# A change to a kernel

A Trainium2 kernel in raw Bass. Each change is traced through the code before it is run; then its result is given, and at the end why.

## The reference

~~~python
import numpy as np
import jax
import jax.numpy as jnp
def _softmax(x, axis=-1):
    return jax.nn.softmax(x, axis=axis)
def _gelu(x):
    return jax.nn.gelu(x, approximate=True)
def _silu(x):
    return jax.nn.silu(x)
def _sigmoid(x):
    return jax.nn.sigmoid(x)
def _layernorm(x, axis=-1, eps=1e-05):
    m = jnp.mean(x, axis=axis, keepdims=True)
    v = jnp.var(x, axis=axis, keepdims=True)
    return (x - m) / jnp.sqrt(v + eps)
def _scatter_add(tgt, idx, src, axis=0):
    return tgt.at[idx].add(src)
def _segment_sum(src, seg, n):
    return jax.ops.segment_sum(src, seg, n)
kernel_name = 'mk_adaln_d1_jaxref_r8_cde214'
def setup_inputs(seed: int=0):
    np.random.seed(seed)
    _w = jnp.asarray
    def _L0_attn_setup():
        import math
        import jax, jax.numpy as jnp
        import numpy as np
        N_HEADS = 16
        D_EMBED = 128
        key = jax.random.key(seed)
        ks = jax.random.split(key, 5)
        b, l, d = (2, 256, D_EMBED)
        return {'x': jax.random.normal(ks[0], (b, l, d), dtype=jnp.float32), 'w_in': jax.random.normal(ks[1], (3 * d, d), dtype=jnp.float32) * 0.02, 'b_in': jax.random.normal(ks[2], (3 * d,), dtype=jnp.float32) * 0.02, 'w_out': jax.random.normal(ks[3], (d, d), dtype=jnp.float32) * 0.02, 'b_out': jax.random.normal(ks[4], (d,), dtype=jnp.float32) * 0.02}
    _L0_attn_in = _L0_attn_setup()
    def _L0_ffn_setup():
        import jax, jax.numpy as jnp
        import numpy as np
        B, S, D, E, F = (2, 256, 128, 14, 256)
        key = jax.random.key(seed)
        k = jax.random.split(key, 4)
        h = jax.random.normal(k[0], (B, S, D), dtype=jnp.float32)
        router_w = jax.random.normal(k[1], (D, E), dtype=jnp.float32) * 0.02
        w1 = jax.random.uniform(k[2], (E, D, F), dtype=jnp.float32, minval=-1.0, maxval=1.0) * float(np.sqrt(6.0 / D))
        w2 = jax.random.uniform(k[3], (E, F, D), dtype=jnp.float32, minval=-1.0, maxval=1.0) * float(np.sqrt(6.0 / F))
        b1 = jnp.zeros((E, F), dtype=jnp.float32)
        b2 = jnp.zeros((E, D), dtype=jnp.float32)
        return {'h': h, 'router_w': router_w, 'w1': w1, 'b1': b1, 'w2': w2, 'b2': b2}
    _L0_ffn_in = _L0_ffn_setup()
    _L0_c = _w((lambda *s: np.random.randn(*s).astype(np.float32) * 0.05)(32, 128))
    _L0_wmod = _w((lambda *s: np.random.randn(*s).astype(np.float32) * 0.05)(128, 6 * 128) * 128 ** (-0.5))
    _d = {'L0_attn_x': _L0_attn_in['x'], 'L0_attn_w_in': _L0_attn_in['w_in'], 'L0_attn_b_in': _L0_attn_in['b_in'], 'L0_attn_w_out': _L0_attn_in['w_out'], 'L0_attn_b_out': _L0_attn_in['b_out'], 'L0_ffn_router_w': _L0_ffn_in['router_w'], 'L0_ffn_w1': _L0_ffn_in['w1'], 'L0_ffn_b1': _L0_ffn_in['b1'], 'L0_ffn_w2': _L0_ffn_in['w2'], 'L0_ffn_b2': _L0_ffn_in['b2'], 'L0_c': _L0_c, 'L0_wmod': _L0_wmod}
    _x0 = _d['L0_attn_x']
    _d['L0_attn_x'] = jax.random.normal(jax.random.fold_in(jax.random.key(seed), 1), (32, 256, 128), dtype=_x0.dtype)
    del _x0
    return _d
def reference(L0_attn_x, L0_attn_w_in, L0_attn_b_in, L0_attn_w_out, L0_attn_b_out, L0_ffn_router_w, L0_ffn_w1, L0_ffn_b1, L0_ffn_w2, L0_ffn_b2, L0_c, L0_wmod):
    def _L0_attn_ref(x, w_in, b_in, w_out, b_out):
        import math
        import jax, jax.numpy as jnp
        import numpy as np
        N_HEADS = 16
        D_EMBED = 128
        b, l, d = x.shape
        h = N_HEADS
        scale = 1.0 / math.sqrt(d // h)
        x_proj = (x @ w_in.T + b_in).reshape(b, l, h, -1)
        q, k, v = jnp.split(x_proj, 3, axis=-1)
        att = jnp.einsum('blhd,bmhd->blmh', q, k) * scale
        att = jax.nn.softmax(att, axis=2)
        opt = jnp.einsum('blmh,blhd->blhd', att, v).reshape(b, l, d)
        return opt @ w_out.T + b_out
    def _L0_ffn_ref(h, router_w, w1, b1, w2, b2):
        import jax, jax.numpy as jnp
        import numpy as np
        B, S, D, E, F = (2, 256, 128, 14, 256)
        Bb, Ss, Dd = h.shape
        x = h.reshape(-1, Dd)
        logits = x @ router_w
        assignments = jnp.argmax(logits, axis=-1)
        probs = jax.nn.softmax(logits, axis=-1)
        weights = jnp.take_along_axis(probs, assignments[:, None], axis=1)[:, 0]
        hid = jnp.einsum('nd,edf->nef', x, w1) + b1
        hid = jax.nn.gelu(hid, approximate=False)
        all_out = jnp.einsum('nef,efd->ned', hid, w2) + b2
        sel = jnp.take_along_axis(all_out, assignments[:, None, None], axis=1)[:, 0, :]
        moe_out = (sel * weights[:, None]).reshape(Bb, Ss, Dd)
        return moe_out
    x = L0_attn_x
    mod = (_silu(L0_c) @ L0_wmod).reshape(L0_c.shape[0], 6, 1, -1)
    sa, ca, ga, sb, cb, gb = (mod[:, 0], mod[:, 1], mod[:, 2], mod[:, 3], mod[:, 4], mod[:, 5])
    ga = (2 * (ga >= 0) - 1) * jnp.maximum(jnp.abs(ga), 0.25)
    gb = (2 * (gb >= 0) - 1) * jnp.maximum(jnp.abs(gb), 0.25)
    h = _layernorm(x, axis=-1) * (1 + ca) + sa
    x = x + ga * _L0_attn_ref(h, L0_attn_w_in, L0_attn_b_in, L0_attn_w_out, L0_attn_b_out)
    h = _layernorm(x, axis=-1) * (1 + cb) + sb
    x = x + gb * _L0_ffn_ref(h, L0_ffn_router_w, L0_ffn_w1, L0_ffn_b1, L0_ffn_w2, L0_ffn_b2)
    return x
_drawn_inputs = setup_inputs
def setup_inputs(seed=0):
    import zlib
    import numpy as np
    out = dict(_drawn_inputs(seed))
    spreads = {'L0_ffn_b1': (0.0, 2.0), 'L0_ffn_b2': (0.0, 2.0)}
    factors = {'L0_attn_w_in': 4.175, 'L0_attn_b_in': 8.0, 'L0_attn_w_out': 4.152, 'L0_attn_b_out': 8.0}
    for name, (base, spread) in spreads.items():
        noise = np.random.default_rng([zlib.crc32(name.encode()), seed]).standard_normal(out[name].shape)
        drawn = base * np.exp(spread * noise) if base else spread * noise
        out[name] = jnp.asarray(drawn.astype(out[name].dtype))
    for name, factor in factors.items():
        out[name] = (out[name] * factor).astype(out[name].dtype)
    return out
~~~

## The kernel

This version passes the check below. Parts that the changes do not touch are left out, as marked.

~~~python
from contextlib import ExitStack
import concourse.bass as bass
from concourse import mybir
from concourse.alu_op_type import AluOpType as ALU
F32 = mybir.dt.float32
BF16 = mybir.dt.bfloat16
I32 = mybir.dt.int32
ACT = mybir.ActivationFunctionType
AX_X = mybir.AxisListType.X
ds = bass.ds
P = 128
D = 128
B = 32
L = 256
LT = L // P
T = B * LT
NTOK = B * L
H = 16
DH = D // H
E = 14
# ... lines 21 to 28 left out
Q_PART = [0, 1, 2, 0, 1, 0]
K_PART = [0, 0, 0, 1, 1, 2]
COMBOS = len(Q_PART)
ROWS = 8
ROOM = NTOK + P
# ... lines 34 to 43 stand in the diff
MAP_AT = EARLY_AT - 7
PRIMED = 4
FIRST = 2
# ... lines 47 to 52 stand in the diff
X_CHUNKS = [(0, 1), (1, 2), (2, 4), (4, 8)] + [(8 + 2 * n, 10 + 2 * n) for n in range(X_LATE)]
# ... lines 54 to 56 left out
def need(eng, sem, value):
    if isinstance(value, int) and value <= 0:
        return
    eng.wait_ge(sem, value)
class Steps:
    def __init__(self, eng, sem, held):
        self.eng, self.sem, self.held, self.n = eng, sem, held, 0
    def then(self, ins):
        self.after(self.did(ins))
    def did(self, ins):
        self.n += 1
        ins.then_inc(self.sem, 1)
        return self.n
    def after(self, n, plain=False):
        self.eng.wait_ge(self.sem, n)
        if plain:
            self.plain()
    def plain(self):
        self.eng.sem_inc(self.held, 1)
# ... lines 76 to 88 left out
class Group:
# ... lines 90 to 93 left out
    def at(self, b):
        first = self.tiles.start + LT * self.batches.index(b)
# ... lines 96 to 98 left out
PAIRED = 14
GROUPS = B - PAIRED
RING_MOD = 8
RING_ROWS = 6
# ... lines 103 to 108 left out
    return Group(b.n - 2 * PAIRED - 2 + PAIRED - 1) if b.n >= 2 * PAIRED + 2 else None
def leaving(b):
    late = b.n - 2 * PAIRED - 2
    return (b.n - 5,) if late < 0 else (b.n - 5 + late, b.n - 4 + late)
PADS = [(0, 6), (6, 8), (8, 10), (10, 12), (12, 14), (14, E + 1)]
def over_batches(iteration, drain):
    for k in range(B):
        iteration(Batch(k))
    drain()
def in_range(j):
    return 0 <= j < NT
def over_tiles(step, begin, lag):
# ... lines 121 to 132 stand in the diff
        def ps(name, shape, dt=F32):
            return ctx.enter_context(nc.psum_tensor(name, shape, dt))
        def sem(name):
            return ctx.enter_context(nc.semaphore(name))
# ... lines 137 to 142 left out
        table = dram("table", (PAD_AT + ROOM, ROW))
        x_tiles = x.rearrange("b (t p) d -> p (b t) d", p=P)
        out_rows = out.rearrange("b l d -> (b l) d")
        ident_s = sb("ident_s", [P, P])
        before_s = sb("before_s", [P, P], BF16)
        before_f = sb("before_f", [P, P])
        ones_s = sb("ones_s", [P, P], BF16)
# ... lines 150 to 160 left out
        expert_s = sb("expert_s", [P, 3, E])
# ... lines 162 to 171 left out
        scale_a = sb("scale_a", [P, B])
        minus_half = sb("minus_half", [P, 2 * LT])
        eps_s = sb("eps_s", [P, 2 * LT])
        table_first = sb("table_first", [P, 6])
        pad_tile = sb("pad_tile", [P, ROW])
        x_s = sb("x_s", [P, T, D])
        out_room = sb("out_room", [P, SLOTS, D])
        q_stack = [sb(f"q_stack{p}", [P, HALF, L], BF16) for p in range(2)]
        k_stack = [sb(f"k_stack{p}", [P, HALF, L], BF16) for p in range(2)]
# ... lines 181 to 205 left out
        first = sb("first", [P, 2 * LT, E])
# ... lines 207 to 212 left out
        next_row = sb("next_row", [P, E])
        token_id = sb("token_id", [P, LT], I32)
# ... lines 215 to 228 stand in the diff
        early_k = sb("early_k", [EARLY, 2, E])
# ... lines 230 to 239 stand in the diff
        hid = sb("hid", [P, BUFS, FH, P])
        y_biased_s = sb("y_biased_s", [P, 2, D])
        y_gated_s = sb("y_gated_s", [P, 2, D])
        out_s = [out_room[:, s, :] for s in range(SLOTS)]
        scores = ps("scores", [P, RING, 1024])
        side_a = ps("side_a", [P, 512])
        side_b = ps("side_b", [P, 512])
# ... lines 247 to 252 left out
        rank_p = side_b[:, L + 32:L + 32 + (2 * LT + 1) * E].rearrange("p (t e) -> p t e", e=E)
# ... lines 254 to 261 stand in the diff
        w_qk_loaded = sem("w_qk_loaded")
        w_in_loaded = sem("w_in_loaded")
# ... lines 264 to 281 left out
        mod_taken = sem("mod_taken")
        mod_ready = sem("mod_ready")
        mod_stored = sem("mod_stored")
        mod_b_loaded = [sem(f"mod_b_loaded{r}") for r in range(RING_MOD)]
        pad_set = sem("pad_set")
        pad_stored = sem("pad_stored")
        dve_steps = sem("dve_steps")
        pool_steps = sem("pool_steps")
        dve_held = sem("dve_held")
        sp_held = sem("sp_held")
# ... lines 292 to 329 left out
        counted = sem("counted")
# ... lines 331 to 337 left out
        early_known = sem("early_known")
# ... lines 339 to 344 stand in the diff
        w1_ready = sem("w1_ready")
# ... lines 346 to 348 left out
        y_biased = sem("y_biased")
# ... lines 350 to 356 stand in the diff
        LOADS_MOE = 3 * E // 2
        block = ctx.enter_context(nc.Block())
        def load_many(eng, row, at, n, low, high):
            return nc.values_load_multi_w_load_instructions(
                row[0:1, ds(at, n)], (eng.engine,), min_val=low, max_val=high,
                skip_runtime_bounds_check_because="counts and experts are bounded by the shapes")[1]
# ... lines 363 to 374 left out
        def load_stacks_by(eng, p, sides):
            for side in sides:
                to, part_of = ((q_stack, Q_PART), (k_stack, K_PART))[side]
# ... lines 378 to 381 left out
        def _(sp):
# ... lines 383 to 390 left out
            sp.dma_start(w_out_s[:, :], w_out).then_inc(w_in_loaded, 16)
            sp.dma_start(b_out_s[:, :], b_out.broadcast_to([B, D])).then_inc(w_in_loaded, 16)
            sp.dma_start(router_s[:, :], router_w).then_inc(w_in_loaded, 16)
# ... lines 394 to 398 left out
                             parts[:, p].rearrange("r q s t -> r (q s) t")).then_inc(parts_stored, 16)
            def parts_landed(b):
                sp.wait_ge(parts_stored, 16 * b.n + 16)
                steps.plain()
            def pad_front(n):
# ... lines 404 to 410 stand in the diff
            sp.dma_start(parts_dram[0, 0].rearrange("s r t -> r s t"), parts[:, 0, 0]).then_inc(parts_stored, 16)
# ... lines 412 to 442 left out
            def iteration(b):
# ... lines 444 to 463 left out
                if b.n == 0:
                    sp.wait_ge(bias_stored, 16)
                    sp.dma_start(bias_rows[:, :, :].rearrange("r b d -> r (b d)"), bias_dram).then_inc(bias_loaded, 16)
                load_late(b)
                if b.n + 1 < len(PADS):
                    pad_front(b.n + 1)
                if b.ago(-2).there():
# ... lines 471 to 489 stand in the diff
            pool.memset(ones_s[:, :], 1.0).then_inc(consts_set, 1)
# ... lines 491 to 498 stand in the diff
# ... lines 499 to 532 left out
            def modulate2(b):
                pool.wait_ge(xhat2_ready, b.done())
                steps.then(pool.tensor_tensor(h_scaled[:, :, :], xhat2[:, :, :], mod_row(b, MOD_SCALE), ALU.mult))
                pool.tensor_tensor(rows[b.slot(RING_ROWS)][:, :, H2:H2 + D], h_scaled[:, :, :], mod_row(b, MOD_SHIFT),
                                   ALU.add).then_inc(h2_ready, 1)
            def weigh_rows(b):
                g = group_of(b.n)
                pool.wait_ge(weighed, g.n + 1)
                r, at = b.slot(RING_ROWS), g.at(b.n)
                steps.then(pool.tensor_scalar(rows[r][:, :, ID:ROW].bitcast(I32), token_id[:, :].rearrange("p (t o) -> p t o", o=1),
                                              L * b.n + L, None, ALU.add))
                pool.tensor_tensor(rows[r][:, :, GW:GW + D], mod_row(b, MOD_GB), per_row(weight[g.n % 2][:, at]),
                                   ALU.mult).then_inc(weighted, 1)
            def scatter(b, tiles):
                g = group_of(b.n)
                r, at = b.slot(RING_ROWS), g.at(b.n)
                if b.n == 0:
                    pool.wait_ge(pad_stored, 16 * len(PADS))
                pool.wait_ge(placed, g.n + 1)
                if b.n < B - LATE:
                    pool.wait_ge(weighted, b.done())
# ... lines 554 to 566 left out
            def iteration(b):
# ... lines 568 to 577 left out
                for n in leaving(b):
                    if n >= 0:
# ... lines 580 to 585 stand in the diff
                    if n >= 0:
                        scatter(Batch(n), range(1) if n == B - LATE - 1 else range(LT))
            def drain():
# ... lines 589 to 598 left out
# ... lines 599 to 610 stand in the diff
            act.dma_start(ident_s[:, :], ident).then_inc(w_qk_loaded, 16)
# ... lines 612 to 631 left out
            def iteration(b):
# ... lines 633 to 667 left out
            act.dma_start(b_v_s[:, :], b_v.rearrange("o d -> d o")).then_inc(w_in_loaded, 16)
# ... lines 669 to 674 stand in the diff
            act.wait_ge(b_taken, 1)
            act.wait_ge(first_q_done, 1)
            act.activation(first[0][:, 0, :], first_qk[0], ACT.Identity, bias=b_qk_s[:, 1, 0:1]).then_inc(first_high, 1)
            act.wait_ge(qk_done, 1)
            act.activation(first[1][:, 0, :], first_qk[1], ACT.Identity, bias=b_qk_s[:, 1, 1:2]).then_inc(first_high, 1)
            act.wait_ge(first_rest, 1)
            act.copy(first[0][:, 1, :], rest[:, 0, :]).then_inc(first_middle, 1)
            act.wait_ge(qk_ready, 1)
            act.copy(first[1][:, 1, :], rest[:, 1, :]).then_inc(first_middle, 1)
# ... lines 684 to 691 left out
        def _(pe):
# ... lines 693 to 821 left out
            experts = []
# ... lines 823 to 832 stand in the diff
                need(pe, x_t_ready, j - 1)
                pe.transpose(turned[s % 2], rows_in[s][:, H2:H2 + D], ident_s[:, :]).then_inc(x_turned, 1)
# ... lines 835 to 849 left out
            def tile(j, s, turn):
# ... lines 851 to 859 stand in the diff
# ... lines 860 to 908 left out
        def _(dve):
# ... lines 910 to 1024 left out
                step["first"] = steps.did(dve.scalar_tensor_tensor(out=first[:, g.tiles, :], in0=below[:, g.tiles, :], scalar=0.0,
                                                    in1=per_tile(g, expert_s[:, 0, :]), op0=ALU.is_ge, op1=ALU.mult))
# ... lines 1027 to 1029 left out
            def mark(g):
                steps.after(step["rank"])
                need(dve, ranked, g.n)
                dve.tensor_tensor(one_hot[:, g.tiles, :], first[:, g.tiles, :], bcast(rank_top[:, g.tiles]), ALU.is_equal).then_inc(hot_ready, 1)
            def find_place(g):
                dve.wait_ge(ranked, g.n + 1)
                step["place"] = steps.did(dve.tensor_tensor(place[:, 0, g.tiles, :], rank_p[:, g.tiles, :],
                                                            per_tile(g, next_row[:, :]), ALU.add))
# ... lines 1038 to 1043 stand in the diff
                steps.after(step["own"])
                dve.tensor_reduce(place_i[g.n % RING_ROWS][:, g.tiles], place[:, 1, g.tiles, :], AX_X, ALU.max).then_inc(placed, 1)
# ... lines 1046 to 1052 left out
            def weigh_rows(b):
                g = group_of(b.n)
                r, at = b.slot(RING_ROWS), g.at(b.n)
# ... lines 1056 to 1136 left out
            def prepare_below():
# ... lines 1138 to 1140 left out
                dve.tensor_tensor(below_it[:, :, :], of_e, than_e, ALU.is_gt)
# ... lines 1142 to 1148 stand in the diff
                dve.tensor_scalar(partition[:, 1:2], partition[:, 0:1], float(L), None, ALU.add)
                steps.then(dve.tensor_scalar(first_row_of[:, :], expert_s[0:NT, 2, :], float(P), None, ALU.add))
            n_full, n_below, n_upto, n_rest, n_taken = (early_f[:, k, :] for k in range(5))
# ... lines 1152 to 1159 left out
            def early_below():
                steps.after(step["early"])
                each = n_full.rearrange("p (o e) -> p o e", o=1).broadcast_to([NT, E, E])
# ... lines 1163 to 1194 left out
            def iteration(b):
# ... lines 1196 to 1300 left out
                if tail.there():
# ... lines 1302 to 1314 stand in the diff
                steps.then(dve.tensor_tensor(tiles_below[:, :, :], below_it[:, :, :], each, ALU.mult))
                steps.then(dve.tensor_reduce(n_below, tiles_below[:, :, :], AX_X, ALU.add))
# ... lines 1317 to 1343 stand in the diff
                dve.tensor_copy(w1_e[:, j % BUFS, :], w1x_s[:, ds(experts[j], 1), :].rearrange("p o f -> p (o f)")).then_inc(w1_ready, 1)
            def bias_y(n):
                k = n % SLOTS
# ... lines 1347 to 1354 stand in the diff
                dve.tensor_tensor(y_gated_s[:, k % 2, :], y_biased_s[:, k % 2, :], rows_in[k][:, GW:GW + D],
                                  ALU.mult).then_inc(y_gated, 1)
# ... lines 1357 to 1373 stand in the diff
# ... lines 1374 to 1377 left out
                else:
# ... lines 1379 to 1382 left out
                    if in_range(n):
# ... lines 1384 to 1389 stand in the diff
                    map_columns()
            def drain():
# ... lines 1392 to 1445 left out
# ... lines 1446 to 1457 stand in the diff
    b_in = inp["L0_attn_b_in"].reshape(H, 3, DH)
# ... lines 1459 to 1464 stand in the diff
# ... lines 1465 to 1476 left out
# ... lines 1477 to 1482 stand in the diff
# ... lines 1483 to 1496 left out
~~~

## The check

Each version is built for the chip and then run in the instruction-level simulator with its race detector on. The run must end, and the outputs must be finite and agree with the reference within bounds. A version can fail by a data race, a semaphore race, a deadlock, NaN or inf, wrong values, a read of memory that it has not written, or a refusal by the build. The simulator fills memory that was never written with NaN and refuses most reads of bytes that still belong to an earlier tile.

## Change 1, to the kernel above

~~~diff
--- before.py
+++ after.py
@@ -34,10 +34,13 @@
 PAD_AT = E * ROOM
 H2, X2, GW, ID = 0, D, 2 * D, 3 * D
 ROW = 3 * D + 1
-NO_TOKEN = float(1 << 20)
+OUT = D + 1
 SLOTS = 16
 NT = T + E - 1
 TURNS = NT // SLOTS
+WHOLE = T - (E - 1)
+SHARED = NT - WHOLE
+PACKED = T - WHOLE
 EARLY = 12
 EARLY_AT = 24
 EARLY_STEP = 2
@@ -47,6 +50,8 @@
 LATE = 3
 AT_W1, AT_W2, AT_OUT = 2, 4, 5
 MAP_TURNED = 9
+SHARED_AT = 16
+SHARED_TURNED = SHARED_AT + 15
 BUFS = 4
 W1X = F + FH
 X_LATE = 12
@@ -121,12 +126,15 @@
     for j in range(begin, NT + lag):
         step(j, j % SLOTS, j // SLOTS)
 def map_reload(j):
-    return EARLY <= j < NT and (j - EARLY) % SLOTS == 0
+    return {EARLY: SLOTS, EARLY + SLOTS: SLOTS, EARLY + 2 * SLOTS: WHOLE - EARLY - 2 * SLOTS,
+            WHOLE: SLOTS, WHOLE + SLOTS: NT - WHOLE - SLOTS}.get(j, 0)
+def merged_by(slot):
+    return slot - WHOLE + E
 def early_slots(b):
     first = EARLY_STEP * (b.n - EARLY_AT)
     return range(first, first + EARLY_STEP) if 0 <= first < EARLY else ()
 def build_adaln_attention_moe(nc, x, w_qkv, b_qk, b_v, w_out, b_out, router_w, w1x, w2, b2, c_t, wmod,
-                              ident, before, expert_row, first_row, tile_numbers, token_numbers, out):
+                              ident, before, expert_row, first_row, tile_numbers, shared_numbers, token_numbers, out):
     with ExitStack() as ctx:
         def sb(name, shape, dt=F32):
             return ctx.enter_context(nc.sbuf_tensor(name, shape, dt))
@@ -215,14 +223,27 @@
         count_f = sb("count_f", [P, 8, E])
         count_i = sb("count_i", [P, 2, E], I32)
         tile_no = sb("tile_no", [NT, 2])
+        shared_no = sb("shared_no", [SHARED, 6])
         x_room = x_s[:, :, :].rearrange("p t d -> p (t d)")
         in_expert = sb("in_expert", [NT, 3, E])
         below_it = sb("below_it", [NT, E, E])
         tiles_below = sb("tiles_below", [NT, E, E])
         sums_of = sb("sums_of", [NT, 4, E])
-        map_p = sb("map_p", [NT, 4, E])
-        map_f = sb("map_f", [NT, 7])
-        overlap = sb("overlap", [NT, NT], BF16)
+        map_p = sb("map_p", [NT, 2, E])
+        map_f = sb("map_f", [NT, 4])
+        rest_i = sb("rest_i", [SHARED, 4, E], I32)
+        rest_f = sb("rest_f", [SHARED, 4, E])
+        spans = sb("spans", [SHARED, E])
+        bounds = sb("bounds", [SHARED, 2, 2, E])
+        in_span = sb("in_span", [SHARED, 3, 2, E])
+        starts = sb("starts", [SHARED, 2, 2, E])
+        shared_of = sb("shared_of", [SHARED, 6, 2, E])
+        shared_p = sb("shared_p", [SHARED, 6, 2 * E])
+        shared_f = sb("shared_f", [SHARED, 2, 6])
+        edges = sb("edges", [SHARED, 2, SHARED], BF16)
+        from_low = sb("from_low", [P, SHARED])
+        mine = sb("mine", [P, SHARED], I32)
+        packed = sb("packed", [P, PACKED, OUT], I32)
         first_row_of = sb("first_row_of", [NT, E])
         early_i = sb("early_i", [NT, 2, E], I32)
         early_f = sb("early_f", [NT, 5, E])
@@ -230,10 +251,10 @@
         early_col = sb("early_col", [EARLY, 4])
         early_out = sb("early_out", [EARLY, 2], I32)
         partition = sb("partition", [P, 2])
-        mask_i = sb("mask_i", [P, NT], I32)
-        ids_s = sb("ids_s", [P, SLOTS], I32)
         expert_now = sb("expert_now", [1, (TURNS + 1) * SLOTS], I32)
         tile_row = sb("tile_row", [1, (TURNS + 1) * SLOTS], I32)
+        end_row = sb("end_row", [1, E], I32)
+        packed_now = sb("packed_now", [1, 2 * SLOTS], I32)
         rows_in = [x_room[:, s * ROW:s * ROW + ROW] for s in range(SLOTS)]
         x_t = sb("x_t", [P, BUFS, P])
         w1_e = sb("w1_e", [P, BUFS, W1X])
@@ -254,8 +275,9 @@
         first_qk = [scores[:, 2, 512:512 + L], scores[:, 1, 0:L]]
         hidden = [scores[:, 2, m * 512:m * 512 + F] for m in range(2)]
         expert_out = [scores[:, 0, m * 512:m * 512 + D] for m in range(2)]
-        map_out = [side_a[0:1, n * NT:n * NT + NT] for n in range(2)]
-        mask_p = side_a[:, L:L + NT]
+        map_out = [side_a[0:1, n * NT:n * NT + WHOLE - EARLY] for n in range(2)]
+        shared_out = [side_b[0:1, n * SHARED:n * SHARED + SHARED] for n in range(3)]
+        edges_p = side_b[:, L:L + 2 * SHARED].rearrange("p (k v) -> p k v", k=2)
         turned = [scores[:, 1, m * 512:m * 512 + P] for m in range(2)]
         c_loaded = sem("c_loaded")
         wmod_loaded = sem("wmod_loaded")
@@ -339,6 +361,7 @@
         map_set = sem("map_set")
         map_turned = sem("map_turned")
         map_ready = sem("map_ready")
+        merged = sem("merged")
         rows_loaded = [sem(f"rows_loaded{s}") for s in range(SLOTS)]
         x_turned = sem("x_turned")
         x_t_ready = sem("x_t_ready")
@@ -350,7 +373,7 @@
         y_gated = sem("y_gated")
         out_ready = sem("out_ready")
         out_stored = [sem(f"out_stored{s}") for s in range(SLOTS)]
-        LOADS_IN = 9
+        LOADS_IN = 10
         SETS = 4
         LOADS_STACK = 2 * COMBOS
         LOADS_QK = 2
@@ -404,7 +427,7 @@
                 first, end = PADS[n]
                 sp.dma_start(table.rearrange("(e r) c -> r e c", r=ROOM)[0:P, first:end, :],
                              pad_tile[:, :].rearrange("p (o c) -> p o c", o=1).broadcast_to([P, end - first, ROW])).then_inc(pad_stored, 16)
-            sp.wait_ge(pad_set, 2)
+            sp.wait_ge(pad_set, 1)
             pad_front(0)
             sp.wait_ge(stacks_set, 4)
             sp.wait_ge(first_q_ready, 1)
@@ -471,19 +494,30 @@
                     parts_landed(b.ago(-2))
                     sp.wait_ge(scored, PAIRS * b.n + PAIRS)
                     load_stacks_by(sp, b.slot(2), (0, 1))
-            over_batches(iteration, lambda: None)
+            def fill_ends():
+                sp.wait_ge(pad_stored, 16 * len(PADS))
+                sp.wait_ge(map_set, 1)
+                for end in load_many(sp, end_row, 0, E, 0, PAD_AT):
+                    sp.dma_start(table[ds(end, P), :], pad_tile[:, :]).then_inc(pad_stored, 16)
+            over_batches(iteration, fill_ends)
             sp.wait_ge(map_ready, 1)
             rows_of = [None] * EARLY
             for r in range(RING_ROWS):
                 sp.wait_ge(scattered[r], 16 * LT * len(range(r, B, RING_ROWS)))
             def load(j, s, turn):
+                if j == WHOLE:
+                    sp.wait_ge(map_ready, 2)
+                    sp.wait_ge(pad_stored, 16 * (len(PADS) + E))
                 if map_reload(j):
-                    rows_of.extend(load_many(sp, tile_row, j, min(SLOTS, NT - j), 0, PAD_AT))
-                need(sp, out_stored[s], 16 * turn)
+                    rows_of.extend(load_many(sp, tile_row, j, map_reload(j), 0, PAD_AT))
+                if j - SLOTS < WHOLE:
+                    need(sp, out_stored[s], 16 * turn)
+                else:
+                    sp.wait_ge(merged, j - SLOTS - WHOLE + 1)
                 sp.dma_start(rows_in[s][:, :], table[ds(rows_of[j], P), :]).then_inc(rows_loaded[s], 16)
             over_tiles(load, EARLY, 0)
             for s in range(SLOTS):
-                sp.wait_ge(out_stored[s], 16 * len(range(s, NT, SLOTS)))
+                sp.wait_ge(out_stored[s], 16 * len(range(s, T, SLOTS)))
         @block.gpsimd
         def _(pool):
             steps = Steps(pool, pool_steps, pool_held)
@@ -491,8 +525,7 @@
             pool.memset(minus_half[:, :], -0.5).then_inc(consts_set, 1)
             pool.memset(eps_s[:, :], EPS).then_inc(consts_set, 1)
             pool.memset(one_hot[:, :, :], 0.0).then_inc(consts_set, 1)
-            pool.memset(pad_tile[:, 0:ID], 0.0).then_inc(pad_set, 1)
-            pool.memset(pad_tile[:, ID:ROW].bitcast(I32), int(NO_TOKEN)).then_inc(pad_set, 1)
+            pool.memset(pad_tile[:, :], 0.0).then_inc(pad_set, 1)
             for stack in (q_stack[1], k_stack[1]):
                 pool.memset(stack[:, :, :].bitcast(F32), 0.0).then_inc(stacks_set, 1)
             pool.wait_ge(consts_set, SETS)
@@ -580,6 +613,8 @@
                         weigh_rows(Batch(n))
                 if b.ago(-3).there():
                     normalise_x(b.ago(-3))
+                if b.n == 0:
+                    pool.memset(packed[:, :, :], 0).then_inc(pad_set, 1)
                 for s in early_slots(b):
                     pool.wait_ge(rows_loaded[s], 16)
                 for n in leaving(b):
@@ -599,12 +634,17 @@
                 store(1, 1, 0)
                 scatter(last, range(LT))
             def store(j, s, turn):
-                pool.wait_ge(out_ready, j + 1)
-                ids = rows_in[s][:, ID:ROW].bitcast(I32) if j < EARLY else ids_s[:, s:s + 1]
+                if j < WHOLE:
+                    pool.wait_ge(out_ready, j + 1)
+                    ids, rows_of_it = rows_in[s][:, ID:ROW].bitcast(I32), out_s[s][:, :]
+                else:
+                    pool.wait_ge(merged, merged_by(j))
+                    ids, rows_of_it = packed[:, j - WHOLE, D:OUT], packed[:, j - WHOLE, 0:D].bitcast(F32)
                 pool.indirect_dma_start(out_rows, bass.IndirectOffsetOnAxis(ap=ids, axis=0),
-                                        out_s[s][:, :], None, bounds_check=NTOK - 1, oob_is_err=False).then_inc(out_stored[s], 16)
+                                        rows_of_it, None).then_inc(out_stored[s], 16)
             over_batches(iteration, drain)
-            over_tiles(store, FIRST, 0)
+            for j in range(FIRST, T):
+                store(j, j % SLOTS, j // SLOTS)
         @block.scalar
         def _(act):
             act.dma_start(wmod_s[:, 0:2 * D], wmod[:, 0:2 * D]).then_inc(wmod_loaded, 16)
@@ -669,6 +709,7 @@
             act.dma_start(before_f[:, :], before).then_inc(w_in_loaded, 16)
             act.dma_start(expert_s[:, :, :], expert_row.broadcast_to([P, 3 * E])).then_inc(w_in_loaded, 16)
             act.dma_start(tile_no[:, :], tile_numbers).then_inc(w_in_loaded, 16)
+            act.dma_start(shared_no[:, :], shared_numbers).then_inc(w_in_loaded, 16)
             act.dma_start(token_id[:, :], token_numbers).then_inc(w_in_loaded, 16)
             act.dma_start(next_row[:, :], first_row.broadcast_to([P, E])).then_inc(w_in_loaded, 16)
             first = [parts[:, 0, side, :, :] for side in range(2)]
@@ -823,10 +864,16 @@
             def load_experts(at, n):
                 experts.extend(load_many(pe, expert_now, at, n, 0, E - 1))
             def turn_map():
-                pe.wait_ge(map_set, 1)
-                for n in range(2):
-                    pe.matmul(map_out[n], map_f[:, 4 + n:5 + n], ident_s[0:NT, 0:NT], start=True, stop=True)
-                pe.matmul(mask_p, ones_s[0:NT, :], overlap[:, :], start=True, stop=True).then_inc(map_turned, 1)
+                pe.wait_ge(map_set, 2)
+                for n, column in enumerate((0, 2)):
+                    last = pe.matmul(map_out[n], map_f[0:WHOLE - EARLY, column:column + 1], ident_s[0:WHOLE - EARLY, 0:WHOLE - EARLY],
+                                     start=True, stop=True)
+                last.then_inc(map_turned, 1)
+            def turn_shared():
+                pe.wait_ge(map_set, 3)
+                for n in range(3):
+                    pe.matmul(shared_out[n], shared_f[:, 1, n:n + 1], ident_s[0:SHARED, 0:SHARED], start=True, stop=True)
+                pe.matmul(edges_p, ones_s[0:SHARED, :], edges[:, :, :], start=True, stop=True).then_inc(map_turned, 1)
             def turn_tile(j):
                 s = j % SLOTS
                 pe.wait_ge(rows_loaded[s], 16 * (j // SLOTS) + 16)
@@ -851,9 +898,13 @@
                 if map_reload(j):
                     if j == EARLY:
                         pe.wait_ge(map_ready, 1)
-                    load_experts(j, min(SLOTS, NT - j))
+                    if j == WHOLE:
+                        pe.wait_ge(map_ready, 2)
+                    load_experts(j, map_reload(j))
                 if j == MAP_TURNED:
                     turn_map()
+                if j == SHARED_TURNED:
+                    turn_shared()
                 if in_range(j):
                     turn_tile(j)
                 if PRIMED <= j - AT_W1 < NT:
@@ -1038,6 +1089,9 @@
             def count_rows(g):
                 steps.after(step["place"])
                 dve.tensor_tensor(next_row[:, :], next_row[:, :], rank_p[:, 2 * LT, :], ALU.add).then_inc(counted, 1)
+            def note_ends():
+                dve.wait_ge(counted, GROUPS)
+                dve.tensor_copy(end_row[:, :], next_row[0:1, :]).then_inc(map_set, 1)
             def own_place(g):
                 step["own"] = steps.did(dve.tensor_tensor(place[:, 1, g.tiles, :], place[:, 0, g.tiles, :], one_hot[:, g.tiles, :], ALU.mult))
             def note_place(g):
@@ -1142,7 +1196,10 @@
                 for v in (expert_now, tile_row):
                     steps.then(dve.memset(v[:, :], 0))
             def prepare_map():
-                dve.memset(sums_of[:, 0, :], 1.0)
+                dve.memset(shared_of[:, 2, 0, :], 0.0)
+                dve.memset(shared_of[:, 5, :, :], 1.0)
+                for k in range(2):
+                    dve.tensor_copy(shared_of[:, 0, k, :], expert_s[0:SHARED, 1, :])
                 steps.then(dve.tensor_copy(sums_of[:, 1, :], expert_s[0:NT, 1, :]))
                 dve.tensor_copy(partition[:, 0:1], token_id[:, 0:1])
             def prepare_rows():
@@ -1302,13 +1359,14 @@
                     weigh_values(tail)
                 if norm.there():
                     take_logits(norm)
-            experts = []
+            experts, packed_at = [], []
             def load_experts(at, n):
                 experts.extend(load_many(dve, expert_now, at, n, 0, E - 1))
+            def load_packed(at, n):
+                packed_at.extend(load_many(dve, packed_now, at, n, 0, PACKED - 1))
             def map_counts():
                 dve.wait_ge(counted, GROUPS)
-                steps.then(dve.scalar_tensor_tensor(out=early_i[:, 0, :], in0=next_row[0:NT, :], scalar=float(P - 1), in1=sums_of[:, 3, :],
-                                                    op0=ALU.add, op1=ALU.subtract))
+                steps.then(dve.tensor_tensor(early_i[:, 0, :], next_row[0:NT, :], sums_of[:, 3, :], ALU.subtract))
                 steps.then(dve.tensor_scalar(early_i[:, 1, :], early_i[:, 0, :], P.bit_length() - 1, None, ALU.arith_shift_right))
                 steps.then(dve.tensor_copy(n_full, early_i[:, 1, :]))
                 each = n_full.rearrange("p (o e) -> p o e", o=1).broadcast_to([NT, E, E])
@@ -1317,27 +1375,106 @@
                 step["map"] = steps.did(dve.tensor_tensor(n_upto, n_below, n_full, ALU.add))
             def map_rows():
                 steps.after(step["map"])
-                dve.scalar_tensor_tensor(out=sums_of[:, 2, :], in0=n_upto, scalar=-float(P), in1=next_row[0:NT, :],
+                dve.scalar_tensor_tensor(out=sums_of[:, 2, :], in0=n_below, scalar=-float(P), in1=sums_of[:, 3, :],
                                          op0=ALU.mult, op1=ALU.add)
                 tile = tile_no[:, 1:2].rearrange("p (a o) -> p a o", o=1).broadcast_to([NT, 2, E])
                 steps.then(dve.tensor_tensor(in_expert[:, 0:2, :], tile, early_f[:, 1:3, :], ALU.is_ge))
                 steps.then(dve.tensor_tensor(in_expert[:, 2, :], in_expert[:, 0, :], in_expert[:, 1, :], ALU.subtract))
-                steps.then(dve.tensor_tensor(map_p[:, :, :], in_expert[:, 2:3, :].broadcast_to([NT, 4, E]), sums_of[:, :, :], ALU.mult))
-                step["map"] = steps.did(dve.tensor_reduce(map_f[:, 0:4], map_p[:, :, :], AX_X, ALU.add))
+                steps.then(dve.tensor_tensor(map_p[:, :, :], in_expert[:, 2:3, :].broadcast_to([NT, 2, E]), sums_of[:, 1:3, :], ALU.mult))
+                step["map"] = steps.did(dve.tensor_reduce(map_f[:, 0:2], map_p[:, :, :], AX_X, ALU.add))
             def map_columns():
                 steps.after(step["map"])
-                dve.tensor_copy(map_f[:, 4:5], map_f[:, 1:2])
-                steps.then(dve.scalar_tensor_tensor(out=map_f[:, 5:6], in0=map_f[:, 0:1], scalar=tile_no[:, 0:1], in1=map_f[:, 2:3],
-                                                    op0=ALU.mult, op1=ALU.add))
-                steps.then(dve.scalar_tensor_tensor(out=map_f[:, 6:7], in0=map_f[:, 3:4], scalar=-float(PAD_AT), in1=map_f[:, 5:6],
-                                                    op0=ALU.add, op1=ALU.subtract))
-                dve.tensor_scalar(overlap[:, :], ident_s[0:NT, 0:NT], map_f[:, 6:7], 0.0, ALU.mult, ALU.max).then_inc(map_set, 1)
+                dve.tensor_tensor(map_f[:, 2:3], map_f[:, 1:2], tile_no[:, 0:1], ALU.add).then_inc(map_set, 1)
             def take_map():
                 dve.wait_ge(map_turned, 1)
-                dve.tensor_copy(expert_now[:, EARLY:NT], map_out[0][:, 0:NT - EARLY])
-                dve.tensor_scalar(tile_row[:, EARLY:NT], map_out[1][:, 0:NT - EARLY], float(PAD_AT), None, ALU.add)
-                dve.tensor_scalar(mask_i[:, :], mask_p, partition[:, 1:2], NO_TOKEN, ALU.is_gt, ALU.mult).then_inc(map_ready, 1)
+                dve.tensor_copy(expert_now[:, EARLY:WHOLE], map_out[0])
+                dve.tensor_scalar(tile_row[:, EARLY:WHOLE], map_out[1], float(PAD_AT), None, ALU.add).then_inc(map_ready, 1)
                 dve.wait_ge(map_ready, 1)
+                steps.plain()
+            i_rest, i_places, i_above, i_tiles = (rest_i[:, k, :] for k in range(4))
+            f_rest, f_places, f_above, f_tiles = (rest_f[:, k, :] for k in range(4))
+            full_s, below_s, upto_s = (early_f[0:SHARED, k, :] for k in range(3))
+            n_all = early_f[0:SHARED, 2, E - 1:E]
+            def summed_below(to, v):
+                each = v.rearrange("p (o e) -> p o e", o=1).broadcast_to([SHARED, E, E])
+                steps.then(dve.tensor_tensor(tiles_below[0:SHARED, :, :], below_it[0:SHARED, :, :], each, ALU.mult))
+                step["shared"] = steps.did(dve.tensor_reduce(to, tiles_below[0:SHARED, :, :], AX_X, ALU.add))
+            def shared_rest():
+                dve.tensor_copy(bounds[:, :, 0, :], early_f[0:SHARED, 1:3, :])
+                step["shared"] = steps.did(dve.tensor_scalar(i_rest, early_i[0:SHARED, 0, :], P - 1, None, ALU.bitwise_and))
+            def shared_rest_f():
+                steps.after(step["shared"])
+                step["shared"] = steps.did(dve.tensor_copy(f_rest, i_rest))
+            def shared_places():
+                steps.after(step["shared"])
+                summed_below(f_places, f_rest)
+            def shared_places_i():
+                steps.after(step["shared"])
+                step["shared"] = steps.did(dve.tensor_copy(i_places, f_places))
+            def shared_split():
+                steps.after(step["shared"])
+                dve.tensor_scalar(i_above, i_places, P - 1, None, ALU.bitwise_and)
+                step["shared"] = steps.did(dve.tensor_scalar(i_tiles, i_places, P.bit_length() - 1, None, ALU.arith_shift_right))
+            def shared_split_f():
+                steps.after(step["shared"])
+                step["shared"] = steps.did(dve.tensor_copy(rest_f[:, 2:4, :], rest_i[:, 2:4, :]))
+            def shared_spans():
+                steps.after(step["shared"])
+                steps.then(dve.tensor_tensor(spans[:, :], f_above, f_rest, ALU.add))
+                steps.then(dve.tensor_scalar(starts[:, 0, 0, :], spans[:, :], float(P), None, ALU.is_gt))
+                step["shared"] = steps.did(dve.scalar_tensor_tensor(out=starts[:, 0, 1, :], in0=f_rest, scalar=0.0, in1=starts[:, 0, 0, :],
+                                                                    op0=ALU.is_gt, op1=ALU.add))
+            def shared_before():
+                steps.after(step["shared"])
+                summed_below(spans[:, :], starts[:, 0, 1, :])
+            def shared_bounds():
+                steps.after(step["shared"])
+                dve.tensor_tensor(shared_of[:, 2, 1, :], f_tiles, spans[:, :], ALU.subtract)
+                steps.then(dve.tensor_scalar(bounds[:, 0, 1, :], spans[:, :], n_all, None, ALU.add))
+                step["shared"] = steps.did(dve.tensor_tensor(bounds[:, 1, 1, :], bounds[:, 0, 1, :], starts[:, 0, 1, :], ALU.add))
+            def shared_low():
+                steps.after(step["shared"])
+                dve.tensor_scalar(shared_of[:, 3, 0, :], below_s, float(P), None, ALU.mult)
+                dve.scalar_tensor_tensor(out=shared_of[:, 3, 1, :], in0=bounds[:, 0, 1, :], scalar=float(P), in1=f_above,
+                                         op0=ALU.mult, op1=ALU.add)
+                dve.scalar_tensor_tensor(out=starts[:, 1, 1, :], in0=full_s, scalar=float(P), in1=sums_of[0:SHARED, 3, :],
+                                         op0=ALU.mult, op1=ALU.add)
+                step["shared"] = steps.did(dve.tensor_copy(starts[:, 1, 0, :], sums_of[0:SHARED, 3, :]))
+            def shared_high():
+                steps.after(step["shared"])
+                dve.tensor_tensor(shared_of[:, 1, :, :], starts[:, 1, :, :], shared_of[:, 3, :, :], ALU.subtract)
+                dve.tensor_scalar(shared_of[:, 4, 0, :], upto_s, float(P), None, ALU.mult)
+                step["shared"] = steps.did(dve.tensor_tensor(shared_of[:, 4, 1, :], shared_of[:, 3, 1, :], f_rest, ALU.add))
+            def shared_in():
+                steps.after(step["shared"])
+                visit = shared_no[:, 5:6].rearrange("p (a o) -> p a o", o=1).broadcast_to([SHARED, 2, 2 * E])
+                steps.then(dve.tensor_tensor(in_span[:, 0:2, :, :].rearrange("p k l e -> p k (l e)"), visit,
+                                             bounds[:, :, :, :].rearrange("p k l e -> p k (l e)"), ALU.is_ge))
+                step["shared"] = steps.did(dve.tensor_tensor(in_span[:, 2, :, :], in_span[:, 0, :, :], in_span[:, 1, :, :], ALU.subtract))
+            def shared_columns():
+                steps.after(step["shared"])
+                here = in_span[:, 2:3, :, :].rearrange("p o l e -> p o (l e)").broadcast_to([SHARED, 6, 2 * E])
+                steps.then(dve.tensor_tensor(shared_p[:, :, :], here, shared_of[:, :, :, :].rearrange("p k l e -> p k (l e)"), ALU.mult))
+                step["shared"] = steps.did(dve.tensor_reduce(shared_f[:, 0, :], shared_p[:, :, :], AX_X, ALU.add))
+            def shared_edges():
+                steps.after(step["shared"])
+                dve.scalar_tensor_tensor(out=shared_f[:, 1, 1:2], in0=shared_f[:, 0, 5:6], scalar=shared_no[:, 1:2], in1=shared_f[:, 0, 1:2],
+                                         op0=ALU.mult, op1=ALU.add)
+                dve.tensor_copy(shared_f[:, 1, 0:1], shared_f[:, 0, 0:1])
+                dve.tensor_scalar(shared_f[:, 1, 2:3], shared_f[:, 0, 2:3], shared_no[:, 2:3], float(PACKED - 1), ALU.add, ALU.min)
+                steps.then(dve.tensor_scalar(shared_f[:, 1, 3:5], shared_f[:, 0, 3:5], shared_no[:, 3:4], None, ALU.add))
+                for k in range(2):
+                    last = dve.tensor_scalar(edges[:, k, :], ident_s[0:SHARED, 0:SHARED], shared_f[:, 1, 3 + k:4 + k], None, ALU.mult)
+                last.then_inc(map_set, 1)
+            def take_shared():
+                dve.wait_ge(map_turned, 2)
+                steps.then(dve.tensor_scalar(from_low[:, :], edges_p[:, 0, :], partition[:, 1:2], -1.0, ALU.is_le, ALU.mult))
+                dve.scalar_tensor_tensor(out=mine[:, :], in0=edges_p[:, 1, :], scalar=partition[:, 1:2], in1=from_low[:, :],
+                                         op0=ALU.is_gt, op1=ALU.mult)
+                dve.tensor_copy(expert_now[:, WHOLE:NT], shared_out[0])
+                dve.tensor_scalar(tile_row[:, WHOLE:NT], shared_out[1], float(PAD_AT), None, ALU.add)
+                dve.tensor_copy(packed_now[:, 0:SHARED], shared_out[2]).then_inc(map_ready, 1)
+                dve.wait_ge(map_ready, 2)
                 steps.plain()
             def fetch_w1(j):
                 need(dve, hid_ready, j - BUFS + 1)
@@ -1347,8 +1484,6 @@
                 dve.wait_ge(y_done, n + 1)
                 dve.tensor_tensor(y_biased_s[:, k % 2, :], expert_out[k % 2],
                                   b2_s[:, ds(experts[n], 1), :].rearrange("p o d -> p (o d)"), ALU.add).then_inc(y_biased, 1)
-                if n >= EARLY:
-                    dve.tensor_tensor(ids_s[:, k:k + 1], rows_in[k][:, ID:ROW].bitcast(I32), mask_i[:, n - EARLY:n - EARLY + 1], ALU.add)
             def gate_y(n):
                 k = n % SLOTS
                 dve.wait_ge(y_biased, n + 1)
@@ -1357,17 +1492,33 @@
             def out_y(n):
                 k = n % SLOTS
                 dve.wait_ge(y_gated, n + 1)
-                dve.tensor_tensor(out_s[k][:, :], y_gated_s[:, k % 2, :], rows_in[k][:, X2:X2 + D], ALU.add).then_inc(out_ready, 1)
+                if n < WHOLE:
+                    dve.tensor_tensor(out_s[k][:, :], y_gated_s[:, k % 2, :], rows_in[k][:, X2:X2 + D], ALU.add).then_inc(out_ready, 1)
+                else:
+                    dve.tensor_tensor(rows_in[k][:, GW:GW + D], y_gated_s[:, k % 2, :], rows_in[k][:, X2:X2 + D], ALU.add).then_inc(out_ready, 1)
+            def merge(n):
+                k, v = n % SLOTS, n - WHOLE
+                dve.wait_ge(out_ready, n + 1)
+                need(dve, merged, v)
+                to = packed[:, ds(packed_at[v], 1), :].rearrange("p o c -> p (o c)")
+                dve.scalar_tensor_tensor(out=to, in0=rows_in[k][:, GW:ROW].bitcast(I32), scalar=mine[:, v:v + 1], in1=to,
+                                         op0=ALU.bitwise_and, op1=ALU.bitwise_or).then_inc(merged, 1)
             def whole_y(n):
                 bias_y(n)
                 gate_y(n)
                 out_y(n)
             def tile(j, s, turn):
+                if j == SHARED_TURNED + 2:
+                    take_shared()
                 if map_reload(j):
-                    load_experts(j, min(SLOTS, NT - j))
+                    load_experts(j, map_reload(j))
                 if j == MAP_TURNED:
                     take_map()
                 n = j - AT_W2
+                if n == WHOLE:
+                    dve.wait_ge(pad_set, 2)
+                if n >= WHOLE and map_reload(n):
+                    load_packed(n - WHOLE, map_reload(n))
                 if n < FIRST:
                     fetch_w1(j)
                 elif n <= PRIMED:
@@ -1384,6 +1535,36 @@
                         gate_y(n)
                     if n > PRIMED + 1:
                         out_y(n - 1)
+                    if n > WHOLE + 1:
+                        merge(n - 2)
+                if j == SHARED_AT:
+                    shared_rest()
+                if j == SHARED_AT + 1:
+                    shared_rest_f()
+                if j == SHARED_AT + 2:
+                    shared_places()
+                if j == SHARED_AT + 3:
+                    shared_places_i()
+                if j == SHARED_AT + 4:
+                    shared_split()
+                if j == SHARED_AT + 5:
+                    shared_split_f()
+                if j == SHARED_AT + 6:
+                    shared_spans()
+                if j == SHARED_AT + 7:
+                    shared_before()
+                if j == SHARED_AT + 8:
+                    shared_bounds()
+                if j == SHARED_AT + 9:
+                    shared_low()
+                if j == SHARED_AT + 10:
+                    shared_high()
+                if j == SHARED_AT + 11:
+                    shared_in()
+                if j == SHARED_AT + 12:
+                    shared_columns()
+                if j == SHARED_AT + 13:
+                    shared_edges()
                 if n == PRIMED - 1:
                     map_rows()
                 if n == PRIMED:
@@ -1446,12 +1627,14 @@
                 invert_weight(other)
                 find_place(other)
                 count_rows(other)
+                note_ends()
                 own_place(other)
                 note_place(other)
                 weigh_rows(last)
                 load_experts(PRIMED, EARLY - PRIMED)
             over_batches(iteration, drain)
             over_tiles(tile, PRIMED, AT_OUT)
+            merge(NT - 1)
 def _laid_out(inp):
     import numpy as np
     w_in = inp["L0_attn_w_in"].reshape(H, 3, DH, D)
@@ -1459,6 +1642,7 @@
     w1 = inp["L0_ffn_w1"].transpose(1, 0, 2)
     b1 = inp["L0_ffn_b1"].reshape(E, FH, P).transpose(2, 0, 1)
     experts = np.arange(E)
+    visits = np.arange(WHOLE - EARLY, NT - EARLY)
     arrays = {
         "x": inp["L0_attn_x"],
         "w_qkv": w_in.transpose(3, 1, 0, 2).reshape(D, 3, D),
@@ -1477,6 +1661,8 @@
         "expert_row": np.concatenate([E - experts, experts, experts * ROOM]).astype(np.float32).reshape(1, 3 * E),
         "first_row": (experts * ROOM).astype(np.float32).reshape(1, E),
         "tile_numbers": np.stack([P * np.arange(NT) - PAD_AT, np.arange(NT)], axis=1).astype(np.float32),
+        "shared_numbers": np.stack([np.zeros(SHARED), P * visits - PAD_AT, visits - (WHOLE - EARLY), -P * visits, -P * visits, visits],
+                                   axis=1).astype(np.float32),
         "token_numbers": np.arange(-L, 0, dtype=np.int32).reshape(LT, P).T,
     }
     return {k: np.ascontiguousarray(v) for k, v in arrays.items()}
~~~

### Trace

1. Hunks in order.
- Constants: `NO_TOKEN` goes; `OUT`=129; T=64, NT=77, so `WHOLE`=51, `SHARED`=26, `PACKED`=13.
- `SHARED_AT`=16, `SHARED_TURNED`=31.
- `map_reload` becomes a table of counts; `merged_by` is new; one DRAM input `shared_numbers` is added.
- SBUF: `shared_no`, `rest_*`, `bounds`, `shared_of`, `edges`, `mine`, `packed` and others come; `overlap`, `mask_i`, `ids_s` go.
- PSUM: `map_out` narrows in `side_a`; `shared_out` and `edges_p` use `side_b`.
- Semaphores: `merged` is new; `map_set`, `map_ready`, `map_turned`, `pad_set`, `pad_stored` get new counts; `LOADS_IN` is 10.
- SP: `fill_ends` and changed reload and reuse waits. Pool: memset of `packed`, new `store`, loop to T.
- PE: new `turn_map`, `turn_shared`.
- DVE: `note_ends`, floor counts, the shared chain, `take_shared`, `merge`. Host: `shared_numbers`.

2. Reloads. 12:16 covers 12..27, 28:16 covers 28..43, 44:51-12-32=7 covers 44..50, 51:16 covers 51..66, 67:10 covers 67..76. The sum is 65 = 77-12, so the lists index correctly. `packed_at` is loaded at n=51 (at 0, 16 values) and n=67 (at 16, 10 values), inside `packed_now` of 32. Around j=55 DVE holds 16 expert and 16 packed registers, more than before. The Trainium skill does not say how many are available; this stays a small risk.

3. Are tiles 12..50 always full? Remainders total at most 14*127=1778 and must be a multiple of 128, so at most 13 tiles. Full tiles are therefore at least 51 = `WHOLE`. With R packed remainder tiles, visits are at most (64-R)+14+(R-1)=77 = NT. Both constants are exact bounds.

4. Tile rows. `map_f[:, 1]` is start - 128*n_below and adds `tile_no` 128*p-PAD_AT; `take_map` adds PAD_AT back. The widths agree: `map_out` is 39 wide and `expert_now[:, EARLY:WHOLE]` is 39. The PE reads columns 0 and 2; column 0 comes from the reduce that `steps.after(step["map"])` waited for. The writing of `sums_of[:, 3]` is left out, but the old overlap formula used it as the first unread row, and so does the new use.

5. Spans. Take above=100, rest=60: sum 160>128, so `starts[:,0,1]`=2. Low at the first visit is 100, high 160: partitions 100..127. Next visit: low -28, high 32: partitions 0..31. Table row is rest_start-above+128*local, so the first window ends before end+P and the second starts before end. With rest=0 the count is 0. With a sum of exactly 128 the strict `is_gt` gives one span. The formulas close.

6. Packed index. A full visit v gives 0+v. A span gives f_tiles - spans_before + v, and v = n_all-39+spans_before+local, hence n_all-39+f_tiles+local. The maximum is 12. An uncovered visit gives min(v,12); at least 13 visits are always covered, so v>=13 and the slot is 12. Its high is -128*visit, never above p, so its mask is 0 and the OR changes no bits. Its table row is PAD_AT, filled by the last `PADS` range.

7. Could bf16 `edges` round? Remainder bounds lie between -128 and 254, all integers below 256. Full and uncovered bounds are multiples of 128 with a factor at most 64. All are exact. Their PE sum has one nonzero term per column. `partition[:,1:2]` is p-256+256=p. `from_low` is -1.0 or 0, and `mine` converts to int -1 or 0.

8. Is `merge` a legal masked OR? Both operations are bitwise on 4-byte elements. The Trainium skill's page on DVE scalar operands says raw-bit mode leaves values unconverted, a 4-byte pointer scalar included. `rows_in[k][:, GW:ROW]` is 385-256=129 columns and matches `OUT`. Output and in1 are the same bytes, not shifted. `need(dve, merged, v)` orders successive read-modify-writes; `wait_ge(out_ready, n + 1)` orders the row write.

9. Initial bytes of `packed`. Pool memsets in batch 0 and raises `pad_set` to 2; DVE waits 2 at n=51. SP waits only 1, raised by the first `pad_tile` memset, on the same Pool queue earlier. SP may therefore start `pad_front(0)` with only `pad_tile` written, which is all it needs.

10. Rows beyond the ends. `note_ends` copies `next_row` after `counted` 18, incrementing `map_set` to 1. SP waits `pad_stored` 96 and `map_set` 1, then writes 128 zero rows at each end. The last expert's end is at most PAD_AT, within the table. Can these hit scattered rows? Scatter targets lie below the end. Can a write touch a concurrent read? Tiles before 51 are full and end at or below end; later loads wait `pad_stored` 16*(6+14)=320. Spill into the next expert's front pad precedes every shared read by that same wait. Front reads reach at most 127 rows below the start, inside the pad or earlier real rows.

11. `pad_stored` mixing: Pool's wait for 96 might be met by end fills, but SP issues those only after its own wait for 96. That closes the semaphore question.

12. Slot reuse. Load 50 waits `out_stored[2]` 48 (stores 2, 18, 34). Load 64 waits `out_stored[0]` 64 (stores 0,16,32,48). Load 67 has j-16=51, so it waits `merged` 1, which `merge(51)` posts after the last use of slot 3. Load 76 waits 10, for merge(60). For n>=51 `out_y` overwrites GW after `wait_ge(y_gated, n + 1)`, so the gate read is complete.

13. Packed stores. Slot i waits i+14: `merged_by(51)`=14, `merged_by(63)`=26. Filling a remainder tile t needs at most 14+t spans after the full visits, so slot i is finished by merge i+14. No later visit names it, except zero-mask visits to slot 12, whose store waits for all 26. Every packed partition is covered since remainders sum to whole tiles; ids are valid without a bounds check. Final waits are four stores per slot, 64, matching range(s,64,16).

14. Last trips. Merge begins at n=53 with 51. The final j is 81, n=77: `out_y(76)`, `merge(75)`; then `merge(NT - 1)` after the loop. Total 26.

15. Does the map handshake deadlock? `map_columns` at DVE j=8 makes `map_set` 2; PE waits at j=9 and DVE takes at j=9. `shared_edges` runs at DVE j=29, making 3; PE turns at 31; DVE takes at 33. DVE j=29 needs only y of n=25, issued by PE about j=29. SP and PE wait `map_ready` 2 at j=51, after DVE 33. No cycle.

16. PSUM. `edges_p` occupies `side_b` columns 256..307, `shared_out` 0..77: one bank. Each matmul group is single, and the Trainium skill's PSUM page says a first matmul clears bits, not data, so the earlier results survive. DVE reads after `map_turned` 2. The old `rank_p` readers on DVE precede `map_set` 3. Other users of `side_b` are left out.

17. Loads and order within the shared chain: ten `w_in_loaded` loads match the added `shared_no`. `shared_of` rows 0, 2 (left half) and 5 are set in `prepare_map`; 1, 3, 4 and row 2's right half before `shared_columns`. Each stage waits on the previous through `step["shared"]`. `take_shared` has one PSUM tensor input per instruction.

18. Space. `packed` adds 6708 bytes and the net growth is around 9 KB per partition; the total cannot be formed from the printed lines.

19. Weighing: no fault was found. The riskiest access is the dynamic write to `packed` beside Pool's stores of other slots, closed by `merged_by` in step 13. What remains is register count, space and the treatment of dynamic addresses by the race detector. The forecast is a pass.

Verdict before the run: it passes the check (chance of passing: 79 in 100).

### Result

The version passed the check.

## Why change 1 passed

A near version produced NaN or inf:

~~~text
NonfiniteError: table has 22715 nan elements, 46.09375%
~~~

From that version to this one (the hunks that bear on the fault; 8 others are left out):

~~~diff
--- before.py
+++ after.py
@@ -116,4 +116,5 @@
     late = b.n - 2 * PAIRED - 2
     return (b.n - 5,) if late < 0 else (b.n - 5 + late, b.n - 4 + late)
+PADS = [(0, 6), (6, 8), (8, 10), (10, 12), (12, 14), (14, E + 1)]
 def over_batches(iteration, drain):
     for k in range(B):
@@ -181,4 +182,5 @@
         eps_s = sb("eps_s", [P, 2 * LT])
         table_first = sb("table_first", [P, 6])
+        pad_tile = sb("pad_tile", [P, ROW])
         x_s = sb("x_s", [P, T, D])
         out_room = sb("out_room", [P, SLOTS, D])
@@ -236,7 +238,7 @@
         in_span = sb("in_span", [SHARED, 3, 2, E])
         starts = sb("starts", [SHARED, 2, 2, E])
-        shared_of = sb("shared_of", [SHARED, 5, 2, E])
-        shared_p = sb("shared_p", [SHARED, 5, 2 * E])
-        shared_f = sb("shared_f", [SHARED, 2, 5])
+        shared_of = sb("shared_of", [SHARED, 6, 2, E])
+        shared_p = sb("shared_p", [SHARED, 6, 2 * E])
+        shared_f = sb("shared_f", [SHARED, 2, 6])
         edges = sb("edges", [SHARED, 2, SHARED], BF16)
         from_low = sb("from_low", [P, SHARED])
@@ -252,4 +254,5 @@
         expert_now = sb("expert_now", [1, (TURNS + 1) * SLOTS], I32)
         tile_row = sb("tile_row", [1, (TURNS + 1) * SLOTS], I32)
+        end_row = sb("end_row", [1, E], I32)
         packed_now = sb("packed_now", [1, 2 * SLOTS], I32)
         rows_in = [x_room[:, s * ROW:s * ROW + ROW] for s in range(SLOTS)]
@@ -303,5 +306,6 @@
         mod_stored = sem("mod_stored")
         mod_b_loaded = [sem(f"mod_b_loaded{r}") for r in range(RING_MOD)]
-        packed_set = sem("packed_set")
+        pad_set = sem("pad_set")
+        pad_stored = sem("pad_stored")
         dve_steps = sem("dve_steps")
         pool_steps = sem("pool_steps")
@@ -424,4 +424,10 @@
                 sp.wait_ge(parts_stored, 16 * b.n + 16)
                 steps.plain()
+            def pad_front(n):
+                first, end = PADS[n]
+                sp.dma_start(table.rearrange("(e r) c -> r e c", r=ROOM)[0:P, first:end, :],
+                             pad_tile[:, :].rearrange("p (o c) -> p o c", o=1).broadcast_to([P, end - first, ROW])).then_inc(pad_stored, 16)
+            sp.wait_ge(pad_set, 1)
+            pad_front(0)
             sp.wait_ge(stacks_set, 4)
             sp.wait_ge(first_q_ready, 1)
@@ -483,9 +489,16 @@
                     sp.dma_start(bias_rows[:, :, :].rearrange("r b d -> r (b d)"), bias_dram).then_inc(bias_loaded, 16)
                 load_late(b)
+                if b.n + 1 < len(PADS):
+                    pad_front(b.n + 1)
                 if b.ago(-2).there():
                     parts_landed(b.ago(-2))
                     sp.wait_ge(scored, PAIRS * b.n + PAIRS)
                     load_stacks_by(sp, b.slot(2), (0, 1))
-            over_batches(iteration, lambda: None)
+            def fill_ends():
+                sp.wait_ge(pad_stored, 16 * len(PADS))
+                sp.wait_ge(map_set, 1)
+                for end in load_many(sp, end_row, 0, E, 0, PAD_AT):
+                    sp.dma_start(table[ds(end, P), :], pad_tile[:, :]).then_inc(pad_stored, 16)
+            over_batches(iteration, fill_ends)
             sp.wait_ge(map_ready, 1)
             rows_of = [None] * EARLY
@@ -494,5 +507,6 @@
             def load(j, s, turn):
                 if j == WHOLE:
-                    sp.wait_ge(shared_ready, 1)
+                    sp.wait_ge(map_ready, 2)
+                    sp.wait_ge(pad_stored, 16 * (len(PADS) + E))
                 if map_reload(j):
                     rows_of.extend(load_many(sp, tile_row, j, map_reload(j), 0, PAD_AT))
@@ -512,4 +526,5 @@
             pool.memset(eps_s[:, :], EPS).then_inc(consts_set, 1)
             pool.memset(one_hot[:, :, :], 0.0).then_inc(consts_set, 1)
+            pool.memset(pad_tile[:, :], 0.0).then_inc(pad_set, 1)
             for stack in (q_stack[1], k_stack[1]):
                 pool.memset(stack[:, :, :].bitcast(F32), 0.0).then_inc(stacks_set, 1)
@@ -1073,4 +1090,7 @@
                 steps.after(step["place"])
                 dve.tensor_tensor(next_row[:, :], next_row[:, :], rank_p[:, 2 * LT, :], ALU.add).then_inc(counted, 1)
+            def note_ends():
+                dve.wait_ge(counted, GROUPS)
+                dve.tensor_copy(end_row[:, :], next_row[0:1, :]).then_inc(map_set, 1)
             def own_place(g):
                 step["own"] = steps.did(dve.tensor_tensor(place[:, 1, g.tiles, :], place[:, 0, g.tiles, :], one_hot[:, g.tiles, :], ALU.mult))
@@ -1178,4 +1198,5 @@
             def prepare_map():
                 dve.memset(shared_of[:, 2, 0, :], 0.0)
+                dve.memset(shared_of[:, 5, :, :], 1.0)
                 for k in range(2):
                     dve.tensor_copy(shared_of[:, 0, k, :], expert_s[0:SHARED, 1, :])
@@ -1433,23 +1454,26 @@
             def shared_columns():
                 steps.after(step["shared"])
-                here = in_span[:, 2:3, :, :].rearrange("p o l e -> p o (l e)").broadcast_to([SHARED, 5, 2 * E])
+                here = in_span[:, 2:3, :, :].rearrange("p o l e -> p o (l e)").broadcast_to([SHARED, 6, 2 * E])
                 steps.then(dve.tensor_tensor(shared_p[:, :, :], here, shared_of[:, :, :, :].rearrange("p k l e -> p k (l e)"), ALU.mult))
                 step["shared"] = steps.did(dve.tensor_reduce(shared_f[:, 0, :], shared_p[:, :, :], AX_X, ALU.add))
             def shared_edges():
                 steps.after(step["shared"])
-                steps.then(dve.tensor_tensor(shared_f[:, 1, :], shared_f[:, 0, :], shared_no[:, 0:5], ALU.add))
-                dve.tensor_scalar(shared_f[:, 1, 2:3], shared_f[:, 1, 2:3], float(PACKED - 1), None, ALU.min)
+                dve.scalar_tensor_tensor(out=shared_f[:, 1, 1:2], in0=shared_f[:, 0, 5:6], scalar=shared_no[:, 1:2], in1=shared_f[:, 0, 1:2],
+                                         op0=ALU.mult, op1=ALU.add)
+                dve.tensor_copy(shared_f[:, 1, 0:1], shared_f[:, 0, 0:1])
+                dve.tensor_scalar(shared_f[:, 1, 2:3], shared_f[:, 0, 2:3], shared_no[:, 2:3], float(PACKED - 1), ALU.add, ALU.min)
+                steps.then(dve.tensor_scalar(shared_f[:, 1, 3:5], shared_f[:, 0, 3:5], shared_no[:, 3:4], None, ALU.add))
                 for k in range(2):
                     last = dve.tensor_scalar(edges[:, k, :], ident_s[0:SHARED, 0:SHARED], shared_f[:, 1, 3 + k:4 + k], None, ALU.mult)
-                last.then_inc(shared_set, 1)
+                last.then_inc(map_set, 1)
             def take_shared():
-                dve.wait_ge(shared_turned, 1)
+                dve.wait_ge(map_turned, 2)
                 steps.then(dve.tensor_scalar(from_low[:, :], edges_p[:, 0, :], partition[:, 1:2], -1.0, ALU.is_le, ALU.mult))
                 dve.scalar_tensor_tensor(out=mine[:, :], in0=edges_p[:, 1, :], scalar=partition[:, 1:2], in1=from_low[:, :],
                                          op0=ALU.is_gt, op1=ALU.mult)
                 dve.tensor_copy(expert_now[:, WHOLE:NT], shared_out[0])
-                dve.tensor_copy(tile_row[:, WHOLE:NT], shared_out[1])
-                dve.tensor_copy(packed_now[:, 0:SHARED], shared_out[2]).then_inc(shared_ready, 1)
-                dve.wait_ge(shared_ready, 1)
+                dve.tensor_scalar(tile_row[:, WHOLE:NT], shared_out[1], float(PAD_AT), None, ALU.add)
+                dve.tensor_copy(packed_now[:, 0:SHARED], shared_out[2]).then_inc(map_ready, 1)
+                dve.wait_ge(map_ready, 2)
                 steps.plain()
             def fetch_w1(j):
@@ -1604,4 +1628,5 @@
                 find_place(other)
                 count_rows(other)
+                note_ends()
                 own_place(other)
                 note_place(other)
@@ -1637,5 +1662,5 @@
         "first_row": (experts * ROOM).astype(np.float32).reshape(1, E),
         "tile_numbers": np.stack([P * np.arange(NT) - PAD_AT, np.arange(NT)], axis=1).astype(np.float32),
-        "shared_numbers": np.stack([np.zeros(SHARED), P * visits, visits - (WHOLE - EARLY), -P * visits, -P * visits, visits],
+        "shared_numbers": np.stack([np.zeros(SHARED), P * visits - PAD_AT, visits - (WHOLE - EARLY), -P * visits, -P * visits, visits],
                                    axis=1).astype(np.float32),
         "token_numbers": np.arange(-L, 0, dtype=np.int32).reshape(LT, P).T,
~~~

The shared visits read 128-row windows from `table`: the start is `rest_start-above+128*local`, so a window may begin below an expert's rows or run past their end. `mine` masks those rows only after they have been read, and the gate, the expert matmuls and the addition have already run on them. Every row of a window must therefore be written.

The near version had no `pad_tile`, no `pad_front`, no `fill_ends`. Its message gives 22715 NaN elements at 46.09375%. That is 59 rows of 385 elements out of 128 × 385 = 49280, so it names one window load with 59 unwritten rows. Whether they lay before the start or past the end is not named. A partial window is likely a span window.

The passing version writes zeros on both sides. `pad_front` fills the front ranges. `note_ends` publishes the ends, and `sp.dma_start(table[ds(end, P), :], pad_tile[:, :])` covers 128 rows after each. `sp.wait_ge(pad_stored, 16 * (len(PADS) + E))` (320) orders these writes before the first shared load.

Uncovered visits were a second exposure: their windows started at `P * visits`, rows 6656 to 8192. With the column of ones and `P * visits - PAD_AT`, their windows now start at row `PAD_AT`, and the last `PADS` range fills those 128 rows. The rule that unwritten memory is NaN comes from the check.

The trace in hindsight. Step 10 decided it, with step 6 for the uncovered visits. Step 10's "inside the pad or earlier real rows" rests on left-out lines, which fix where each expert's rows begin relative to `e*ROOM`. Step 4's reading of `sums_of[:, 3]` and step 16's other users of `side_b` also rest on left-out lines. The pass settles the register count of step 2 and the space of step 18 for this build, and shows that the race detector accepted the dynamic writes to `packed`. The trace named the dynamic write to `packed` as the riskiest access; the near run shows that the unwritten table rows were a real hazard too. The chip itself was not run.

To carry over. When a change reads fixed-size windows at unaligned starts and masks afterwards, check that every row of the first, last and unused windows is written, and that a wait orders those writes before the reads.
